# A change to a kernel

A Trainium2 kernel in Tile for eight cores. Each change is traced through the code before it is run; then its result is given, and at the end why.

## The inputs

From the reference program:

~~~python
kernel_name = 'mk_flamingo_gated_d1_seqx_r4_ce8df3'
~~~

The reference program's inputs, by name, type and shape, before any split over the cores:

~~~text
x: bfloat16 [4, 512, 512]
ctx_1024: bfloat16 [4, 512, 256]
g_xattn: bfloat16 [1]
g_ffn: bfloat16 [1]
L0_xattn_in_proj_w: bfloat16 [512, 256]
L0_xattn_conv_w: bfloat16 [512, 4]
L0_xattn_conv_b: bfloat16 [512]
L0_xattn_x_proj_w: bfloat16 [48, 512]
L0_xattn_dt_proj_w: bfloat16 [512, 16]
L0_xattn_dt_proj_b: bfloat16 [512]
L0_xattn_A_log: bfloat16 [512, 16]
L0_xattn_D: bfloat16 [512]
L0_ffn_gate_w: bfloat16 [16, 512]
L0_ffn_w13: bfloat16 [16, 704, 512]
L0_ffn_w2: bfloat16 [16, 512, 352]
L0_ffn_sw13: bfloat16 [1408, 512]
L0_ffn_sw2: bfloat16 [512, 704]
~~~

## The kernel

This version passes the check below.

~~~python
from concourse import mybir
import concourse.bass as bass
from concourse.masks import make_identity
from concourse.replica_groups import get_cc_xor_peer_info
F32 = mybir.dt.float32
BF = mybir.dt.bfloat16
I32 = mybir.dt.int32
ALU = mybir.AluOpType
AF = mybir.ActivationFunctionType
ET = mybir.EngineType
B2 = ("core_a", "core_b")
L = 128
NCH = 4
G = 8
EARLY = (8, 0, 1, 2, 3)
LATE = (4, 5, 6, 7)
ORDER = EARLY + LATE
def input_shard_spec():
    return {
        "x": (B2, None, None),
        "ctx_1024": (B2, None, None),
        "L0_xattn_dt_proj_w": ("hbm", None),
        "L0_xattn_dt_proj_b": ("hbm",),
        "L0_xattn_A_log": ("hbm", None),
        "L0_xattn_D": ("hbm",),
        "L0_ffn_w13": ("hbm", None, None),
        "L0_ffn_w2": ("hbm", None, None),
        "L0_ffn_sw2": (None, "hbm"),
    }
def kernel(tc, ins, outs):
    nc = tc.nc
    out = outs[0]
    pid = nc.partition_id()
    half = pid % 2
    own = half * 256
    oth = 256 - own
    sides = (own, oth)
    x = ins["x"]
    ctx = ins["ctx_1024"]
    w13 = ins["L0_ffn_w13"]
    w2 = ins["L0_ffn_w2"]
    sw13 = ins["L0_ffn_sw13"]
    sw2 = ins["L0_ffn_sw2"]
    inw = ins["L0_xattn_in_proj_w"]
    cwd = ins["L0_xattn_conv_w"]
    cbd = ins["L0_xattn_conv_b"]
    xpd = ins["L0_xattn_x_proj_w"]
    gw = ins["L0_ffn_gate_w"]
    ALL = [list(range(8))]
    def bcast(ap, shape):
        return ap.broadcast_to(shape)
    with tc.sbuf_pool(name="const", bufs=1) as cp, tc.sbuf_pool(name="work", bufs=2) as wp, tc.tile_pool(name="dram", bufs=1, space=bass.MemoryType.DRAM) as dp, tc.psum_pool(name="ps", bufs=1) as pb, tc.manual_schedule(engines={ET.PE, ET.DVE, ET.Activation, ET.Pool, ET.SP}):
        pro_cm = tc.sbuf_pool(name="pro", bufs=1)
        pro = pro_cm.__enter__()
        def s1tile(shape, dt):
            return pb.tile(shape, dt, name="s1", tag="s1", bufs=2)
        def gutile(shape, dt):
            return pb.tile(shape, dt, name="gu", tag="gu", bufs=4)
        cn = pro.tile([128, 4, 256], BF, name="cn")
        wn = pro.tile([128, 4, 256], BF, name="wn")
        cw = pro.tile([128, 4, 4], BF, name="cw")
        cbr = cp.tile([1, 2, 256], BF, name="cbr")
        xpn = pro.tile([48, 2, 256], BF, name="xpn")
        dtn = pro.tile([128, 2, 16], BF, name="dtn")
        dtT = cp.tile([17, 256], BF, name="dtT")
        Al = pro.tile([128, 2, 16], BF, name="Al")
        Dv = pro.tile([128, 2, 1], BF, name="Dv")
        gx = pro.tile([128, 2], BF, name="gx")
        xe = pro.tile([128, 2, 512], BF, name="xe")
        xtok = cp.tile([128, 4, 512], BF, name="xtok")
        gn = pro.tile([16, 512], BF, name="gn")
        nc.sync.dma_start(out=cn[:], in_=ctx[0, :, :].rearrange("(a p) d -> p a d", p=128))
        for i, o in enumerate(sides):
            nc.scalar.dma_start(out=wn[:, 2 * i:2 * i + 2, :], in_=inw[bass.ds(o, 256), :].rearrange("(a p) d -> p a d", p=128))
        for i, o in enumerate(sides):
            nc.gpsimd.dma_start(out=cw[:, 2 * i:2 * i + 2, :], in_=cwd[bass.ds(o, 256), :].rearrange("(a p) d -> p a d", p=128))
        nc.sync.dma_start(out=dtn[:], in_=ins["L0_xattn_dt_proj_w"][:, :].rearrange("(a p) r -> p a r", p=128))
        nc.sync.dma_start(out=Al[:], in_=ins["L0_xattn_A_log"][:, :].rearrange("(a p) r -> p a r", p=128))
        for i, o in enumerate(sides):
            nc.scalar.dma_start(out=cbr[:, i, :], in_=cbd[bass.ds(o, 256)].rearrange("(o e) -> o e", o=1))
        for i, o in enumerate(sides):
            nc.scalar.dma_start(out=xpn[:, i, :], in_=xpd[:, bass.ds(o, 256)])
        nc.sync.dma_start(out=dtT[16:17, :], in_=ins["L0_xattn_dt_proj_b"][:].rearrange("(o e) -> o e", o=1))
        nc.sync.dma_start(out=xe[:], in_=x[0, bass.ds(own, 256), :].rearrange("(a p) l -> p a l", p=128))
        nc.gpsimd.dma_start(out=gx[:, 0:1], in_=ins["g_xattn"][:].rearrange("(o e) -> o e", o=1).broadcast_to([128, 1]))
        nc.gpsimd.dma_start(out=gx[:, 1:2], in_=ins["g_ffn"][:].rearrange("(o e) -> o e", o=1).broadcast_to([128, 1]))
        nc.gpsimd.dma_start(out=Dv[:], in_=ins["L0_xattn_D"][:].rearrange("(a p o) -> p a o", p=128, o=1))
        W13 = [cp.tile([128, 4, 704], BF, name=f"w13_{e}") for e in range(9)]
        W2 = [cp.tile([128, 3, 512], BF, name=f"w2_{e}") for e in range(9)]
        def load_expert(e):
            if e < 8:
                nc.sync.dma_start_transpose(out=W13[e][:], in_=w13[e, :, :])
                s2 = w2[e, :, :]
            else:
                for i in range(2):
                    nc.sync.dma_start_transpose(out=W13[e][:, :, 352 * i:352 * i + 352], in_=sw13[bass.ds(half * 352 + 704 * i, 352), :])
                s2 = sw2[:, :]
            nc.sync.dma_start_transpose(out=W2[e][:, 0:2, :], in_=s2[:, 0:256])
            nc.sync.dma_start_transpose(out=W2[e][:, 2, :], in_=s2[:, 224:352])
        identf = pro.tile([128, 128], F32, name="identf")
        make_identity(nc, identf[:])
        ident = cp.tile([128, 128], BF, name="ident")
        nc.vector.tensor_copy(ident[:], identf[:])
        nc.gpsimd.dma_start(out=xtok[:], in_=x[0, :, :].rearrange("(a p) l -> p a l", p=128))
        nc.gpsimd.dma_start(out=gn[0:8, :], in_=gw[bass.ds(half * 8, 8), :])
        nc.gpsimd.dma_start(out=gn[8:16, :], in_=gw[bass.ds(8 - half * 8, 8), :])
        ones = cp.tile([128, 128], BF, name="ones")
        nc.vector.memset(ones[:], 1.0)
        onr = cp.tile([1, 256], BF, name="onr")
        nc.vector.memset(onr[:], 1.0)
        dta = cp.tile([17, 512], BF, name="dta")
        nc.vector.memset(dta[:], 1.0)
        xs = cp.tile([128, 4, 515], BF, name="xs")
        nc.vector.memset(xs[:, :, 0:3], 0.0)
        diag = cp.tile([128, 16, 128], BF, name="diag")
        diagD = cp.tile([128, 2, 128], BF, name="diagD")
        tg = cp.tile([128, 2], F32, name="tg")
        An = cp.tile([128, 2, 16], F32, name="An")
        hT = cp.tile([128, 2, 4, 128], BF, name="hT")
        hTf = hT[:].rearrange("p k a b -> p k (a b)")
        WT = cp.tile([128, 2, 4, 128], BF, name="WT")
        xpT = cp.tile([128, 4, 48], BF, name="xpT")
        gT = cp.tile([128, 4, 16], BF, name="gT")
        U = cp.tile([128, 4, 512], BF, name="U")
        sz = cp.tile([128, 2, 512], BF, name="sz")
        delta = cp.tile([128, 2, 512], F32, name="delta")
        du = cp.tile([128, 2, 512], BF, name="du")
        hlast = cp.tile([128, 2, 16], BF, name="hlast")
        dAs = cp.tile([128, 4, G, L], F32, name="dAs")
        fa = dAs[:].rearrange("p a g l -> p (a g l)").bitcast(BF).rearrange("p (u r f) -> p u r f", r=8, u=2)
        bcd = dp.tile([NCH, 32, L], BF, name="bcd")
        yfs = [cp.tile([128, 2, 256], BF, name=f"yf{c}") for c in range(NCH)]
        def ident_b(n):
            return ident[:].rearrange("p (o b) -> p o b", o=1).broadcast_to([128, n, 128])
        def rsqrt(v):
            ve = wp.tile([128, 1], F32, name="rq_ve")
            nc.vector.tensor_scalar(ve[:], v, 1e-5, None, ALU.add)
            y = wp.tile([128, 1], F32, name="rq_y")
            sh = wp.tile([128, 1], I32, name="rq_sh")
            nc.vector.tensor_scalar(sh[:], ve[:].bitcast(I32), 1, None, ALU.arith_shift_right)
            nc.vector.tensor_scalar(y[:].bitcast(I32), sh[:], -1.0, 1597463007.0, ALU.mult, ALU.add)
            a = wp.tile([128, 1], F32, name="rq_a")
            for _ in range(3):
                nc.vector.scalar_tensor_tensor(a[:], y[:], -0.5, y[:], ALU.mult, ALU.mult)
                nc.vector.tensor_tensor(a[:], a[:], ve[:], ALU.mult)
                nc.vector.scalar_tensor_tensor(y[:], a[:], 1.5, y[:], ALU.add, ALU.mult)
            return y
        def layernorm_stats(src):
            mv = wp.tile([128, 2], F32, name="mv")
            st = wp.tile([128, 6], F32, name="st")
            nc.vector.bn_stats(st[:], src)
            nc.vector.bn_aggr(mv[:], st[:])
            return mv, rsqrt(mv[:, 1:2])
        BC = {}
        ready = set()
        def load_bc(c):
            BC[c] = []
            for g in range(2):
                BCt = wp.tile([128, 2, G, L], BF, name="BC", bufs=4)
                nc.gpsimd.dma_start(out=BCt[:].rearrange("p s n l -> p s (n l)"), in_=bcd[c, :, :].rearrange("(o s n) l -> o s (n l)", o=1, s=2)[:, :, 1024 * g:1024 * g + 1024].broadcast_to([128, 2, 1024]))
                BC[c].append(BCt)
        def pre(cs, n, gs):
            for q in range(0, 4, gs):
                p1 = gutile([128, gs, n], F32)
                for j in range(gs):
                    for k in range(2):
                        nc.tensor.matmul(p1[:, j, :], WT[:, k, q + j, :], hTf[:, k, cs:cs + n], start=(k == 0), stop=(k == 1))
                nc.scalar.activation(xs[:, q:q + gs, 3 + cs:3 + cs + n], p1[:], AF.Copy)
                yield
                p2 = gutile([128, gs, n], F32)
                for j in range(gs):
                    eb = q + j
                    nc.tensor.matmul(p2[:, j, :], cbr[:, eb // 2, 128 * (eb % 2):128 * (eb % 2) + 128], onr[:, 0:n], start=True, stop=False)
                    for k in range(4):
                        nc.tensor.matmul(p2[:, j, :], diag[:, 4 * eb + k, :], xs[:, eb, cs + k:cs + k + n], start=False, stop=(k == 3))
                th = wp.tile([128, gs, n], F32, name="th", bufs=1)
                nc.scalar.activation(th[:], p2[:], AF.Tanh, scale=0.5)
                nc.vector.scalar_tensor_tensor(U[:, q:q + gs, cs:cs + n], th[:], 1.0, p2[:], ALU.add, ALU.mult)
                yield
            p3 = gutile([32, n], F32)
            for eb in range(4):
                nc.tensor.matmul(p3[:], xpT[:, eb, 16:48], U[:, eb, cs:cs + n], start=(eb == 0), stop=(eb == 3))
            p4 = gutile([16, n], F32)
            for eb in range(4):
                nc.tensor.matmul(p4[:], xpT[:, eb, 0:16], U[:, eb, cs:cs + n], start=(eb == 0), stop=(eb == 3))
            bc = wp.tile([32, n], BF, name="bc")
            nc.scalar.activation(bc[:], p3[:], AF.Copy)
            for c in range(cs // L, (cs + n) // L):
                nc.gpsimd.dma_start(out=bcd[c, :, :], in_=bc[:, c * L - cs:c * L - cs + L])
            nc.scalar.activation(dta[0:16, cs:cs + n], p4[:], AF.Copy)
            p5 = gutile([128, 2, n], F32)
            for eb in range(2):
                nc.tensor.matmul(p5[:, eb, :], dtT[:, 128 * eb:128 * eb + 128], dta[:, cs:cs + n], start=True, stop=True)
            t = wp.tile([128, 2, n], F32, name="sp", bufs=1)
            nc.scalar.activation(t[:], p5[:], AF.Abs)
            nc.scalar.activation(t[:], t[:], AF.Exp, scale=-1.0)
            nc.scalar.activation(t[:], t[:], AF.Ln, bias=1.0)
            yield
            nc.vector.scalar_tensor_tensor(delta[:, :, cs:cs + n], p5[:], 0.0, t[:], ALU.max, ALU.add)
            nc.vector.scalar_tensor_tensor(du[:, :, cs:cs + n], delta[:, :, cs:cs + n], 0.5, U[:, 0:2, cs:cs + n], ALU.mult, ALU.mult)
            ready.update(range(cs // L, (cs + n) // L))
            yield
        def exps(s, hf):
            c, g, eb = s // 4, s % 4 // 2, s % 2
            for j in range(4 * hf, 4 * hf + 4):
                n = g * G + j
                nc.scalar.activation(dAs[:, s % 4, j, :], delta[:, eb, c * L:c * L + L], AF.Exp, scale=An[:, eb, n:n + 1])
        def pair_allgather(cc, sem, dst, src):
            for arm in tc.SwitchCoreId([ET.Pool], n=128):
                r = arm.logical % 8
                for dx in (0, 1):
                    pi = get_cc_xor_peer_info(arm.logical, dx, node_id_4=arm.node_id_4)
                    ms = [e for e in range(16) if pi.peer_dma_mask >> e & 1]
                    take = ms[0:8] if dx == 0 else ms[-8:]
                    mask = sum(1 << e for e in take)
                    cc.remote_dma(dst[:, r % 2], src[:], remote_sem=sem, pid=pi.peer_pid, routing_id=pi.peer_routing_id, dma_engine_mask=mask)
            cc.wait_inc(sem, 16, acquire=[dst[:]])
        def scans():
            pend = []
            yp = {}
            def flush():
                for c, eb, hc, last in pend:
                    for j in range(4):
                        nc.tensor.matmul(yp[c][:, eb, :], ident[:], hc[:, j, :], start=False, stop=(last and j == 3), skip_group_check=True)
                pend.clear()
            def finish(c):
                cs = c * L
                yg = wp.tile([128, 2, L], BF, name="yg")
                nc.vector.scalar_tensor_tensor(yg[:], yp[c][:], tg[:, 0:1], sz[:, :, cs:cs + L], ALU.mult, ALU.mult)
                pt = s1tile([128, 2, 128], BF)
                for eb in range(2):
                    nc.tensor.transpose(pt[:, eb, :], yg[:, eb, :], ident[:])
                ys = wp.tile([128, 256], BF, name="ys")
                nc.scalar.activation(ys[:].rearrange("p (a b) -> p a b", a=2), pt[:], AF.Copy)
                with tc.collective(replica_groups=ALL, shared_outs=[yfs[c][:]], sems=1, alternate_barrier_sems=True) as cc:
                    pair_allgather(cc, cc.sems[0], yfs[c], ys)
            for s in range(4 * NCH):
                c, g, eb = s // 4, s % 4 // 2, s % 2
                cs = c * L
                if s % 4 == 0 and c > 0:
                    flush()
                db = wp.tile([128, G, L], BF, name="db")
                h = wp.tile([128, G, L], BF, name="h", bufs=3)
                for hf in range(2):
                    if s + 2 < 4 * NCH and (s + 2) // 4 in ready:
                        exps(s + 2, hf)
                    elif s + 2 < 4 * NCH:
                        late.append((s + 2, hf))
                    if hf == 0:
                        nc.vector.tensor_tensor(db[:], du[:, eb:eb + 1, cs:cs + L].broadcast_to([128, G, L]), BC[c][g][:, 0, :, :], ALU.mult)
                    for j in range(4 * hf, 4 * hf + 4):
                        n = g * G + j
                        init = 0.0 if c == 0 else hlast[:, eb, n:n + 1]
                        nc.vector.tensor_tensor_scan(h[:, j, :], dAs[:, s % 4, j, :], db[:, j, :], init, ALU.mult, ALU.add)
                    hx = 2 * (s % 4) + hf
                    hc = wp.tile([128, 4, L], BF, name="hc", bufs=4)
                    onv = (c > 0 and hx in (1, 2, 3)) or (c == NCH - 1 and hx == 7)
                    eng = nc.vector if onv else nc.gpsimd
                    eng.tensor_tensor(hc[:], h[:, 4 * hf:4 * hf + 4, :], BC[c][g][:, 1, 4 * hf:4 * hf + 4, :], ALU.mult)
                    if c > 0 and hx == 6 and c + 1 < NCH:
                        load_bc(c + 1)
                    if hf == 1 and c + 1 < NCH:
                        nc.gpsimd.tensor_copy(hlast[:, eb, g * G:g * G + G], h[:, :, L - 1])
                    if not (hx == 0 and c > 0):
                        flush()
                    if hx == 0:
                        if c > 0:
                            finish(c - 1)
                        yp[c] = pb.tile([128, 2, L], F32, name="yp")
                        for e2 in range(2):
                            nc.tensor.matmul(yp[c][:, e2, :], diagD[:, e2, :], U[:, e2, cs:cs + L], start=(e2 == 0), stop=False, skip_group_check=True)
                    pend.append((c, eb, hc, hx == 7))
                    yield
            flush()
            finish(NCH - 1)
            nc.gpsimd.memset(dAs[:], 0.0)
        late = []
        def moe(u, mp):
            yf = yfs[u]
            x1 = mp.tile([128, 512], F32, name="x1", bufs=2)
            nc.vector.tensor_tensor(x1[:], yf[:].rearrange("p a b -> p (a b)"), xtok[:, u, :], ALU.add)
            mv, rs = layernorm_stats(x1[:])
            hn = mp.tile([128, 512], BF, name="hn")
            nc.vector.tensor_scalar(hn[:], x1[:], mv[:, 0:1], rs[:], ALU.subtract, ALU.mult)
            pt = s1tile([128, 4, 128], BF)
            for k in range(4):
                nc.tensor.transpose(pt[:, k, :], hn[:, 128 * k:128 * k + 128], ident[:])
            hT2 = mp.tile([128, 4, L], BF, name="hT2")
            nc.scalar.activation(hT2[:], pt[:], AF.Copy)
            pl = s1tile([128, 16], F32)
            for k in range(4):
                nc.tensor.matmul(pl[:], hT2[:, k, :], gT[:, k, :], start=(k == 0), stop=(k == 3))
            xh = mp.tile([128, 512], F32, name="xh")
            nc.scalar.activation(xh[:], x1[:], AF.Copy, scale=0.5)
            t8 = mp.tile([128, 8], F32, name="t8")
            nc.vector.max(t8[:], pl[:])
            nm = mp.tile([128, 1], F32, name="nm")
            nc.vector.tensor_scalar(nm[:], t8[:, 0:1], -1.0, None, ALU.mult)
            ex = mp.tile([128, 16], F32, name="ex")
            Z = mp.tile([128, 1], F32, name="Z")
            nc.scalar.activation(ex[:], pl[:], AF.Exp, bias=nm[:], accum_out=Z[:])
            yield
            me = mp.tile([128, 16], F32, name="me")
            S = mp.tile([128, 1], F32, name="S")
            nc.vector.scalar_tensor_tensor(me[:], pl[:], t8[:, 5:6], ex[:], ALU.is_ge, ALU.mult, accum_out=S[:])
            rd = mp.tile([128, 1], F32, name="rd")
            nc.vector.scalar_tensor_tensor(rd[:], Z[:], 1e-20, S[:], ALU.mult, ALU.add)
            nc.vector.reciprocal(rd[:], rd[:])
            cm = mp.tile([128, 8], BF, name="cm")
            nc.vector.tensor_scalar(cm[:], me[:, 0:8], rd[:], None, ALU.mult)
            dg = mp.tile([128, 8, 128], BF, name="dg", bufs=1)
            nc.vector.tensor_tensor(dg[:], ident_b(8), cm[:].rearrange("p (a o) -> p a o", o=1).broadcast_to([128, 8, 128]), ALU.mult)
            cbc = mp.tile([128, 8, L], BF, name="cbc")
            for q in range(2):
                pc = s1tile([128, 4, 128], F32)
                nc.tensor.matmul(pc[:], ones[:], dg[:, 4 * q:4 * q + 4, :], start=True, stop=True)
                nc.scalar.activation(cbc[:, 4 * q:4 * q + 4, :], pc[:], AF.Copy)
            yield
            state = {}
            def second(idx):
                e, act = state.pop(idx)
                if idx == 0:
                    state["acc"] = pb.tile([128, 512], F32, name="acc")
                for k in range(3):
                    nc.tensor.matmul(state["acc"][:], act[:, k, :], W2[e][:, k, :], start=(idx == 0 and k == 0), stop=(idx == 8 and k == 2))
            for idx, e in enumerate(ORDER):
                pg = gutile([128, 3, L], F32)
                pu = gutile([128, 3, L], F32)
                for t, base in ((pg, 0), (pu, 352)):
                    for m, i0 in enumerate((0, 128, 224)):
                        for k in range(4):
                            nc.tensor.matmul(t[:, m, :], W13[e][:, k, base + i0:base + i0 + 128], hT2[:, k, :], start=(k == 0), stop=(k == 3))
                th = mp.tile([128, 3, L], BF, name="tht")
                nc.scalar.activation(th[:], pg[:], AF.Tanh, scale=0.5)
                us = mp.tile([128, 3, L], BF, name="us")
                nc.scalar.activation(us[:], pu[:], AF.Copy)
                s = mp.tile([128, 3, L], BF, name="s")
                nc.vector.scalar_tensor_tensor(s[:], th[:], 1.0, pg[:], ALU.add, ALU.mult)
                if e < 8:
                    nc.vector.tensor_tensor(s[:], s[:], cbc[:, e:e + 1, :].broadcast_to([128, 3, L]), ALU.mult)
                act = mp.tile([128, 3, L], BF, name="act")
                nc.vector.tensor_tensor(act[:], s[:], us[:], ALU.mult)
                state[idx] = (e, act)
                if idx > 0:
                    second(idx - 1)
                yield
            second(8)
            part = mp.tile([128, 512], BF, name="part", bufs=3)
            nc.vector.scalar_tensor_tensor(part[:], state["acc"][:], tg[:, 1:2], xh[:], ALU.mult, ALU.add)
            parts[u] = part
        parts = {}
        def send_to_root(cc, sem, dst, src):
            for arm in tc.SwitchCoreId([ET.Pool], n=128):
                r = arm.logical % 8
                base = arm.logical - r
                pi = get_cc_xor_peer_info(arm.logical, r, node_id_4=arm.node_id_4)
                cc.remote_dma(dst[:, r], src[:], remote_sem=sem, pid=pi.peer_pid, routing_id=pi.peer_routing_id, dma_engine_mask=pi.peer_dma_mask)
                if r == 0:
                    total = sum(get_cc_xor_peer_info(base + q, q, node_id_4=arm.node_id_4).peer_dma_mask.bit_count() for q in range(8))
                    cc.wait_inc(sem, total, acquire=[dst])
        def final(us, mp):
            with tc.collective(replica_groups=ALL, shared_outs=[fa[:, i] for i in range(len(us))], sems=len(us), alternate_barrier_sems=True) as cc:
                for i, u in enumerate(us):
                    send_to_root(cc, cc.sems[i], fa[:, i], parts[u])
            for i, u in enumerate(us):
                fo = mp.tile([128, 4, 512], BF, name="fo", bufs=1)
                pv = fa[:, i].rearrange("p (b h) f -> p b h f", h=2)
                nc.vector.tensor_tensor(fo[:], pv[:, :, 0, :], pv[:, :, 1, :], ALU.add)
                nc.sync.dma_start(out=out[:, u * L:u * L + L, :].rearrange("b p f -> p b f"), in_=fo[:])
        for k in range(2):
            t = gutile([128, 4, 128], BF)
            for lb in range(4):
                nc.tensor.transpose(t[:, lb, :], cn[:, lb, 128 * k:128 * k + 128], ident[:])
            nc.vector.tensor_copy(hT[:, k, :, :], t[:])
        for k in range(2):
            t = gutile([128, 4, 128], BF)
            for eb in range(4):
                nc.tensor.transpose(t[:, eb, :], wn[:, eb, 128 * k:128 * k + 128], ident[:])
            nc.scalar.activation(WT[:, k, :, :], t[:], AF.Copy)
        nc.vector.tensor_tensor(diag[:].rearrange("p (e k) b -> p e k b", k=4), ident[:].rearrange("p (o q b) -> p o q b", o=1, q=1).broadcast_to([128, 4, 4, 128]), cw[:].rearrange("p e (k o) -> p e k o", o=1).broadcast_to([128, 4, 4, 128]), ALU.mult)
        for e in EARLY:
            load_expert(e)
        pA = pre(0, 128, 4)
        next(pA)
        t = s1tile([128, 4, 48], BF)
        for k in range(4):
            nc.tensor.transpose(t[:, k, :], xpn[:, k // 2, 128 * (k % 2):128 * (k % 2) + 128], ident[0:48, 0:48])
        nc.vector.tensor_scalar(xpT[:], t[:], 0.5, None, ALU.mult)
        t = s1tile([16, 2, 128], BF)
        for k in range(2):
            nc.tensor.transpose(t[:, k, :], dtn[:, k, :], ident[:])
        nc.vector.tensor_copy(dtT[0:16, :].rearrange("p (a b) -> p a b", a=2), t[:])
        nc.scalar.activation(An[:], Al[:], AF.Exp)
        nc.vector.tensor_scalar(An[:], An[:], -1.0, None, ALU.mult)
        next(pA)
        next(pA)
        load_bc(0)
        next(pA)
        exps(0, 0)
        exps(0, 1)
        exps(1, 0)
        exps(1, 1)
        zs = []
        for eb in range(2):
            mv, rs = layernorm_stats(xe[:, eb, :])
            z = pro.tile([128, 512], F32, name="z", bufs=2)
            nc.vector.tensor_scalar(z[:], xe[:, eb, :], mv[:, 0:1], rs[:], ALU.subtract, ALU.mult)
            zs.append(z)
        Dvf = pro.tile([128, 2], F32, name="Dvf")
        nc.vector.tensor_scalar(Dvf[:], Dv[:, :, 0], 0.5, None, ALU.mult)
        for eb in range(2):
            nc.vector.tensor_scalar(diagD[:, eb, :], ident[:], Dvf[:, eb:eb + 1], None, ALU.mult)
        nc.scalar.activation(tg[:], gx[:], AF.Tanh)
        ths = []
        for eb in range(2):
            th = pro.tile([128, 512], BF, name="thz", bufs=2)
            nc.scalar.activation(th[:], zs[eb][:], AF.Tanh, scale=0.5)
            ths.append(th)
        S = scans()
        pB = pre(128, 128, 4)
        pC = pre(256, 256, 2)
        def catch_up():
            keep = []
            for s, hf in late:
                if s // 4 in ready:
                    exps(s, hf)
                else:
                    keep.append((s, hf))
            late[:] = keep
        next(S)
        nc.vector.tensor_scalar(tg[:], tg[:], 0.5, None, ALU.mult)
        for eb in range(2):
            nc.vector.scalar_tensor_tensor(sz[:, eb, :], ths[eb][:], 1.0, zs[eb][:], ALU.add, ALU.mult)
        t = s1tile([128, 4, 16], BF)
        for k in range(4):
            nc.tensor.transpose(t[:, k, :], gn[:, 128 * k:128 * k + 128], ident[0:16, 0:16])
        nc.scalar.activation(gT[:], t[:], AF.Copy)
        for _ in range(7):
            next(pB, None)
            catch_up()
            next(S)
        for _ in pB:
            pass
        load_bc(1)
        catch_up()
        for e in EARLY:
            nc.gpsimd.memset(W2[e][0:32, 2, :], 0.0)
        pro_cm.__exit__(None, None, None)
        with tc.sbuf_pool(name="moew", bufs=2) as mp:
            next(S)
            for e in LATE:
                load_expert(e)
            for _ in range(5):
                next(pC, None)
                catch_up()
                next(S)
            for e in LATE:
                nc.gpsimd.memset(W2[e][0:32, 2, :], 0.0)
            heads = {}
            def head(u):
                heads[u] = moe(u, mp)
                next(heads[u])
                return heads[u]
            head(0)
            next(heads[0])
            alive = True
            for u in range(NCH):
                for idx in range(9):
                    next(heads[u])
                    for _ in pC:
                        break
                    catch_up()
                    if alive:
                        alive = next(S, "end") != "end"
                    if idx == 5 and u + 1 < NCH:
                        head(u + 1)
                    if idx == 6 and u + 1 < NCH:
                        next(heads[u + 1])
                next(heads[u], None)
                if u == 2:
                    final((0, 1), mp)
            final((2, 3), mp)
~~~

## The check

Each version is built for the chip and then run in the instruction-level simulator with its race detector on. The run must end, and the outputs must be finite and agree with the reference within bounds. A version can fail by a data race, a semaphore race, a deadlock, NaN or inf, wrong values, a read of memory that it has not written, or a refusal by the build. The simulator fills memory that was never written with NaN and refuses most reads of bytes that still belong to an earlier tile. Tile gives a tile its slot at its first write; tiles of one tag take their slots in the order in which the code first writes them, while other ready work may be reordered; a deadlock over slots is found when the kernel is built.

## Change 1, to the kernel above

~~~diff
--- before.py
+++ after.py
@@ -56,6 +56,12 @@
             return pb.tile(shape, dt, name="s1", tag="s1", bufs=2)
         def gutile(shape, dt):
             return pb.tile(shape, dt, name="gu", tag="gu", bufs=4)
+        identf = pro.tile([128, 128], F32, name="identf")
+        make_identity(nc, identf[:])
+        ident = cp.tile([128, 128], BF, name="ident")
+        nc.vector.tensor_copy(ident[:], identf[:])
+        warm = pro.tile([128, 1], F32, name="warm")
+        nc.scalar.activation(warm[:], identf[:, 0:1], AF.Tanh)
         cn = pro.tile([128, 4, 256], BF, name="cn")
         wn = pro.tile([128, 4, 256], BF, name="wn")
         cw = pro.tile([128, 4, 4], BF, name="cw")
@@ -97,10 +103,6 @@
                 s2 = sw2[:, :]
             nc.sync.dma_start_transpose(out=W2[e][:, 0:2, :], in_=s2[:, 0:256])
             nc.sync.dma_start_transpose(out=W2[e][:, 2, :], in_=s2[:, 224:352])
-        identf = pro.tile([128, 128], F32, name="identf")
-        make_identity(nc, identf[:])
-        ident = cp.tile([128, 128], BF, name="ident")
-        nc.vector.tensor_copy(ident[:], identf[:])
         nc.gpsimd.dma_start(out=xtok[:], in_=x[0, :, :].rearrange("(a p) l -> p a l", p=128))
         nc.gpsimd.dma_start(out=gn[0:8, :], in_=gw[bass.ds(half * 8, 8), :])
         nc.gpsimd.dma_start(out=gn[8:16, :], in_=gw[bass.ds(8 - half * 8, 8), :])
@@ -132,33 +134,57 @@
         yfs = [cp.tile([128, 2, 256], BF, name=f"yf{c}") for c in range(NCH)]
         def ident_b(n):
             return ident[:].rearrange("p (o b) -> p o b", o=1).broadcast_to([128, n, 128])
-        def rsqrt(v):
-            ve = wp.tile([128, 1], F32, name="rq_ve")
-            nc.vector.tensor_scalar(ve[:], v, 1e-5, None, ALU.add)
-            y = wp.tile([128, 1], F32, name="rq_y")
-            sh = wp.tile([128, 1], I32, name="rq_sh")
-            nc.vector.tensor_scalar(sh[:], ve[:].bitcast(I32), 1, None, ALU.arith_shift_right)
-            nc.vector.tensor_scalar(y[:].bitcast(I32), sh[:], -1.0, 1597463007.0, ALU.mult, ALU.add)
-            a = wp.tile([128, 1], F32, name="rq_a")
+        def ln_stats_ops(srcs, res, pool):
+            n = len(srcs)
+            mv = pool.tile([128, n, 2], F32, name="mv")
+            sts = [pool.tile([128, 6], F32, name=f"st{i}") for i in range(n)]
+            ve = pool.tile([128, n], F32, name="rq_ve")
+            hv = pool.tile([128, n], F32, name="rq_hv")
+            sh = pool.tile([128, n], I32, name="rq_sh")
+            y = pool.tile([128, n], F32, name="rq_y")
+            a = pool.tile([128, n], F32, name="rq_a")
+            ops = []
+            for i in range(n):
+                ops.append(lambda i=i: nc.vector.bn_stats(sts[i][:], srcs[i]))
+            for i in range(n):
+                ops.append(lambda i=i: nc.vector.bn_aggr(mv[:, i, :], sts[i][:]))
+            ops.append(lambda: nc.vector.tensor_scalar(ve[:], mv[:, :, 1], 1e-5, None, ALU.add))
+            ops.append(lambda: nc.vector.tensor_scalar(sh[:], ve[:].bitcast(I32), 1, None, ALU.arith_shift_right))
+            ops.append(lambda: nc.vector.tensor_scalar(hv[:], ve[:], -0.5, None, ALU.mult))
+            ops.append(lambda: nc.vector.tensor_scalar(y[:].bitcast(I32), sh[:], -1.0, 1597463007.0, ALU.mult, ALU.add))
             for _ in range(3):
-                nc.vector.scalar_tensor_tensor(a[:], y[:], -0.5, y[:], ALU.mult, ALU.mult)
-                nc.vector.tensor_tensor(a[:], a[:], ve[:], ALU.mult)
-                nc.vector.scalar_tensor_tensor(y[:], a[:], 1.5, y[:], ALU.add, ALU.mult)
-            return y
-        def layernorm_stats(src):
-            mv = wp.tile([128, 2], F32, name="mv")
-            st = wp.tile([128, 6], F32, name="st")
-            nc.vector.bn_stats(st[:], src)
-            nc.vector.bn_aggr(mv[:], st[:])
-            return mv, rsqrt(mv[:, 1:2])
+                ops.append(lambda: nc.vector.tensor_tensor(a[:], y[:], y[:], ALU.mult))
+                ops.append(lambda: nc.vector.tensor_tensor(a[:], a[:], hv[:], ALU.mult))
+                ops.append(lambda: nc.vector.scalar_tensor_tensor(y[:], a[:], 1.5, y[:], ALU.add, ALU.mult))
+            res.append((mv, y))
+            return ops
         BC = {}
         ready = set()
+        bcs = {}
+        fill = []
+        def pop_fill(k=1):
+            for _ in range(k):
+                if fill:
+                    fill.pop(0)()
+        def bc_dma(c, g):
+            BCt = wp.tile([128, 2, G, L], BF, name="BC", bufs=4)
+            nc.gpsimd.dma_start(out=BCt[:].rearrange("p s n l -> p s (n l)"), in_=bcd[c, :, :].rearrange("(o s n) l -> o s (n l)", o=1, s=2)[:, :, 1024 * g:1024 * g + 1024].broadcast_to([128, 2, 1024]))
+            return BCt
+        def bc_pe(c, g):
+            BCt = wp.tile([128, 2, G, L], BF, name="BC", bufs=4)
+            for sd in range(2):
+                for q in range(2):
+                    p = gutile([128, 4, L], F32)
+                    for j in range(4):
+                        row = 16 * sd + g * G + 4 * q + j
+                        nc.tensor.matmul(p[:, j, :], ident[0:32, row:row + 1].broadcast_to([32, 128]), bcs[c][:, 0:L], start=True, stop=True)
+                    if sd == 0:
+                        nc.vector.tensor_copy(BCt[:, sd, 4 * q:4 * q + 4, :], p[:])
+                    else:
+                        nc.scalar.activation(BCt[:, sd, 4 * q:4 * q + 4, :], p[:], AF.Copy)
+            return BCt
         def load_bc(c):
-            BC[c] = []
-            for g in range(2):
-                BCt = wp.tile([128, 2, G, L], BF, name="BC", bufs=4)
-                nc.gpsimd.dma_start(out=BCt[:].rearrange("p s n l -> p s (n l)"), in_=bcd[c, :, :].rearrange("(o s n) l -> o s (n l)", o=1, s=2)[:, :, 1024 * g:1024 * g + 1024].broadcast_to([128, 2, 1024]))
-                BC[c].append(BCt)
+            BC[c] = [bc_dma(c, 0), bc_dma(c, 1)]
         def pre(cs, n, gs):
             for q in range(0, 4, gs):
                 p1 = gutile([128, gs, n], F32)
@@ -175,22 +201,25 @@
                         nc.tensor.matmul(p2[:, j, :], diag[:, 4 * eb + k, :], xs[:, eb, cs + k:cs + k + n], start=False, stop=(k == 3))
                 th = wp.tile([128, gs, n], F32, name="th", bufs=1)
                 nc.scalar.activation(th[:], p2[:], AF.Tanh, scale=0.5)
+                yield
                 nc.vector.scalar_tensor_tensor(U[:, q:q + gs, cs:cs + n], th[:], 1.0, p2[:], ALU.add, ALU.mult)
-                yield
+            yield
+            p4 = gutile([16, n], F32)
+            for eb in range(4):
+                nc.tensor.matmul(p4[:], xpT[:, eb, 0:16], U[:, eb, cs:cs + n], start=(eb == 0), stop=(eb == 3))
             p3 = gutile([32, n], F32)
             for eb in range(4):
                 nc.tensor.matmul(p3[:], xpT[:, eb, 16:48], U[:, eb, cs:cs + n], start=(eb == 0), stop=(eb == 3))
-            p4 = gutile([16, n], F32)
-            for eb in range(4):
-                nc.tensor.matmul(p4[:], xpT[:, eb, 0:16], U[:, eb, cs:cs + n], start=(eb == 0), stop=(eb == 3))
+            nc.scalar.activation(dta[0:16, cs:cs + n], p4[:], AF.Copy)
             bc = wp.tile([32, n], BF, name="bc")
             nc.scalar.activation(bc[:], p3[:], AF.Copy)
-            for c in range(cs // L, (cs + n) // L):
-                nc.gpsimd.dma_start(out=bcd[c, :, :], in_=bc[:, c * L - cs:c * L - cs + L])
-            nc.scalar.activation(dta[0:16, cs:cs + n], p4[:], AF.Copy)
+            bcs[cs // L] = bc
             p5 = gutile([128, 2, n], F32)
             for eb in range(2):
                 nc.tensor.matmul(p5[:, eb, :], dtT[:, 128 * eb:128 * eb + 128], dta[:, cs:cs + n], start=True, stop=True)
+            for c in range(cs // L, (cs + n) // L):
+                nc.gpsimd.dma_start(out=bcd[c, :, :], in_=bc[:, c * L - cs:c * L - cs + L])
+            yield
             t = wp.tile([128, 2, n], F32, name="sp", bufs=1)
             nc.scalar.activation(t[:], p5[:], AF.Abs)
             nc.scalar.activation(t[:], t[:], AF.Exp, scale=-1.0)
@@ -205,7 +234,7 @@
             for j in range(4 * hf, 4 * hf + 4):
                 n = g * G + j
                 nc.scalar.activation(dAs[:, s % 4, j, :], delta[:, eb, c * L:c * L + L], AF.Exp, scale=An[:, eb, n:n + 1])
-        def pair_allgather(cc, sem, dst, src):
+        def send_pair(cc, sem, dst, src):
             for arm in tc.SwitchCoreId([ET.Pool], n=128):
                 r = arm.logical % 8
                 for dx in (0, 1):
@@ -214,102 +243,126 @@
                     take = ms[0:8] if dx == 0 else ms[-8:]
                     mask = sum(1 << e for e in take)
                     cc.remote_dma(dst[:, r % 2], src[:], remote_sem=sem, pid=pi.peer_pid, routing_id=pi.peer_routing_id, dma_engine_mask=mask)
-            cc.wait_inc(sem, 16, acquire=[dst[:]])
         def scans():
             pend = []
             yp = {}
-            def flush():
-                for c, eb, hc, last in pend:
+            st = {}
+            def flush(keep=0):
+                while len(pend) > keep:
+                    c, eb, hc, last = pend.pop(0)
                     for j in range(4):
                         nc.tensor.matmul(yp[c][:, eb, :], ident[:], hc[:, j, :], start=False, stop=(last and j == 3), skip_group_check=True)
-                pend.clear()
-            def finish(c):
+            def open_exchange(c):
+                st["cm"] = tc.collective(replica_groups=ALL, shared_outs=[yfs[c][:]], sems=1, alternate_barrier_sems=True)
+                st["cc"] = st["cm"].__enter__()
+            def gate(c):
                 cs = c * L
-                yg = wp.tile([128, 2, L], BF, name="yg")
-                nc.vector.scalar_tensor_tensor(yg[:], yp[c][:], tg[:, 0:1], sz[:, :, cs:cs + L], ALU.mult, ALU.mult)
+                st["yg"] = wp.tile([128, 2, L], BF, name="yg")
+                nc.vector.scalar_tensor_tensor(st["yg"][:], yp[c][:], tg[:, 0:1], sz[:, :, cs:cs + L], ALU.mult, ALU.mult)
+            def send(c):
                 pt = s1tile([128, 2, 128], BF)
                 for eb in range(2):
-                    nc.tensor.transpose(pt[:, eb, :], yg[:, eb, :], ident[:])
+                    nc.tensor.transpose(pt[:, eb, :], st["yg"][:, eb, :], ident[:])
                 ys = wp.tile([128, 256], BF, name="ys")
                 nc.scalar.activation(ys[:].rearrange("p (a b) -> p a b", a=2), pt[:], AF.Copy)
-                with tc.collective(replica_groups=ALL, shared_outs=[yfs[c][:]], sems=1, alternate_barrier_sems=True) as cc:
-                    pair_allgather(cc, cc.sems[0], yfs[c], ys)
+                send_pair(st["cc"], st["cc"].sems[0], yfs[c], ys)
+            def close_exchange(c):
+                st["cc"].wait_inc(st["cc"].sems[0], 16, acquire=[yfs[c][:]])
+                st["cm"].__exit__(None, None, None)
+                if c == 0:
+                    for e in LATE:
+                        load_expert(e)
             for s in range(4 * NCH):
                 c, g, eb = s // 4, s % 4 // 2, s % 2
                 cs = c * L
-                if s % 4 == 0 and c > 0:
-                    flush()
                 db = wp.tile([128, G, L], BF, name="db")
                 h = wp.tile([128, G, L], BF, name="h", bufs=3)
                 for hf in range(2):
+                    hx = 2 * (s % 4) + hf
                     if s + 2 < 4 * NCH and (s + 2) // 4 in ready:
                         exps(s + 2, hf)
                     elif s + 2 < 4 * NCH:
                         late.append((s + 2, hf))
                     if hf == 0:
                         nc.vector.tensor_tensor(db[:], du[:, eb:eb + 1, cs:cs + L].broadcast_to([128, G, L]), BC[c][g][:, 0, :, :], ALU.mult)
+                    if hx == 1 and c > 0:
+                        send(c - 1)
                     for j in range(4 * hf, 4 * hf + 4):
                         n = g * G + j
                         init = 0.0 if c == 0 else hlast[:, eb, n:n + 1]
                         nc.vector.tensor_tensor_scan(h[:, j, :], dAs[:, s % 4, j, :], db[:, j, :], init, ALU.mult, ALU.add)
-                    hx = 2 * (s % 4) + hf
+                        pop_fill()
                     hc = wp.tile([128, 4, L], BF, name="hc", bufs=4)
-                    onv = (c > 0 and hx in (1, 2, 3)) or (c == NCH - 1 and hx == 7)
-                    eng = nc.vector if onv else nc.gpsimd
+                    eng = nc.vector if c == NCH - 1 and hx == 7 else nc.gpsimd
                     eng.tensor_tensor(hc[:], h[:, 4 * hf:4 * hf + 4, :], BC[c][g][:, 1, 4 * hf:4 * hf + 4, :], ALU.mult)
+                    if c > 0 and hx == 3:
+                        close_exchange(c - 1)
+                    if hx == 6:
+                        open_exchange(c)
                     if c > 0 and hx == 6 and c + 1 < NCH:
                         load_bc(c + 1)
                     if hf == 1 and c + 1 < NCH:
                         nc.gpsimd.tensor_copy(hlast[:, eb, g * G:g * G + G], h[:, :, L - 1])
-                    if not (hx == 0 and c > 0):
-                        flush()
+                    pend.append((c, eb, hc, hx == 7))
                     if hx == 0:
+                        flush(1)
                         if c > 0:
-                            finish(c - 1)
+                            gate(c - 1)
                         yp[c] = pb.tile([128, 2, L], F32, name="yp")
                         for e2 in range(2):
                             nc.tensor.matmul(yp[c][:, e2, :], diagD[:, e2, :], U[:, e2, cs:cs + L], start=(e2 == 0), stop=False, skip_group_check=True)
-                    pend.append((c, eb, hc, hx == 7))
+                    else:
+                        flush(2)
                     yield
             flush()
-            finish(NCH - 1)
+            gate(NCH - 1)
+            send(NCH - 1)
+            close_exchange(NCH - 1)
             nc.gpsimd.memset(dAs[:], 0.0)
         late = []
         def moe(u, mp):
             yf = yfs[u]
             x1 = mp.tile([128, 512], F32, name="x1", bufs=2)
-            nc.vector.tensor_tensor(x1[:], yf[:].rearrange("p a b -> p (a b)"), xtok[:, u, :], ALU.add)
-            mv, rs = layernorm_stats(x1[:])
             hn = mp.tile([128, 512], BF, name="hn")
-            nc.vector.tensor_scalar(hn[:], x1[:], mv[:, 0:1], rs[:], ALU.subtract, ALU.mult)
+            res = []
+            ops = ln_stats_ops([x1[:]], res, mp)
+            (mv, rs), = res
+            fill.append(lambda: nc.vector.tensor_tensor(x1[:], yf[:].rearrange("p a b -> p (a b)"), xtok[:, u, :], ALU.add))
+            fill.extend(ops)
+            fill.append(lambda: nc.vector.tensor_scalar(hn[:], x1[:], mv[:, 0, 0:1], rs[:], ALU.subtract, ALU.mult))
+            yield
+            pop_fill(99)
             pt = s1tile([128, 4, 128], BF)
             for k in range(4):
                 nc.tensor.transpose(pt[:, k, :], hn[:, 128 * k:128 * k + 128], ident[:])
             hT2 = mp.tile([128, 4, L], BF, name="hT2")
             nc.scalar.activation(hT2[:], pt[:], AF.Copy)
+            xh = mp.tile([128, 512], F32, name="xh")
+            nc.scalar.activation(xh[:], x1[:], AF.Copy, scale=0.5)
+            yield
             pl = s1tile([128, 16], F32)
             for k in range(4):
                 nc.tensor.matmul(pl[:], hT2[:, k, :], gT[:, k, :], start=(k == 0), stop=(k == 3))
-            xh = mp.tile([128, 512], F32, name="xh")
-            nc.scalar.activation(xh[:], x1[:], AF.Copy, scale=0.5)
             t8 = mp.tile([128, 8], F32, name="t8")
-            nc.vector.max(t8[:], pl[:])
             nm = mp.tile([128, 1], F32, name="nm")
-            nc.vector.tensor_scalar(nm[:], t8[:, 0:1], -1.0, None, ALU.mult)
             ex = mp.tile([128, 16], F32, name="ex")
             Z = mp.tile([128, 1], F32, name="Z")
+            nc.vector.max(t8[:], pl[:])
+            nc.vector.tensor_scalar(nm[:], t8[:, 0:1], -1.0, None, ALU.mult)
             nc.scalar.activation(ex[:], pl[:], AF.Exp, bias=nm[:], accum_out=Z[:])
             yield
             me = mp.tile([128, 16], F32, name="me")
             S = mp.tile([128, 1], F32, name="S")
-            nc.vector.scalar_tensor_tensor(me[:], pl[:], t8[:, 5:6], ex[:], ALU.is_ge, ALU.mult, accum_out=S[:])
             rd = mp.tile([128, 1], F32, name="rd")
-            nc.vector.scalar_tensor_tensor(rd[:], Z[:], 1e-20, S[:], ALU.mult, ALU.add)
-            nc.vector.reciprocal(rd[:], rd[:])
             cm = mp.tile([128, 8], BF, name="cm")
-            nc.vector.tensor_scalar(cm[:], me[:, 0:8], rd[:], None, ALU.mult)
             dg = mp.tile([128, 8, 128], BF, name="dg", bufs=1)
-            nc.vector.tensor_tensor(dg[:], ident_b(8), cm[:].rearrange("p (a o) -> p a o", o=1).broadcast_to([128, 8, 128]), ALU.mult)
+            fill.append(lambda: nc.vector.scalar_tensor_tensor(me[:], pl[:], t8[:, 5:6], ex[:], ALU.is_ge, ALU.mult, accum_out=S[:]))
+            fill.append(lambda: nc.vector.scalar_tensor_tensor(rd[:], Z[:], 1e-20, S[:], ALU.mult, ALU.add))
+            fill.append(lambda: nc.vector.reciprocal(rd[:], rd[:]))
+            fill.append(lambda: nc.vector.tensor_scalar(cm[:], me[:, 0:8], rd[:], None, ALU.mult))
+            fill.append(lambda: nc.vector.tensor_tensor(dg[:], ident_b(8), cm[:].rearrange("p (a o) -> p a o", o=1).broadcast_to([128, 8, 128]), ALU.mult))
+            yield
+            pop_fill(99)
             cbc = mp.tile([128, 8, L], BF, name="cbc")
             for q in range(2):
                 pc = s1tile([128, 4, 128], F32)
@@ -367,19 +420,26 @@
                 pv = fa[:, i].rearrange("p (b h) f -> p b h f", h=2)
                 nc.vector.tensor_tensor(fo[:], pv[:, :, 0, :], pv[:, :, 1, :], ALU.add)
                 nc.sync.dma_start(out=out[:, u * L:u * L + L, :].rearrange("b p f -> p b f"), in_=fo[:])
+        for e in EARLY:
+            load_expert(e)
         for k in range(2):
             t = gutile([128, 4, 128], BF)
             for lb in range(4):
                 nc.tensor.transpose(t[:, lb, :], cn[:, lb, 128 * k:128 * k + 128], ident[:])
-            nc.vector.tensor_copy(hT[:, k, :, :], t[:])
+            if k == 0:
+                nc.vector.tensor_copy(hT[:, k, :, :], t[:])
+            else:
+                nc.scalar.activation(hT[:, k, :, :], t[:], AF.Copy)
         for k in range(2):
             t = gutile([128, 4, 128], BF)
             for eb in range(4):
                 nc.tensor.transpose(t[:, eb, :], wn[:, eb, 128 * k:128 * k + 128], ident[:])
-            nc.scalar.activation(WT[:, k, :, :], t[:], AF.Copy)
-        nc.vector.tensor_tensor(diag[:].rearrange("p (e k) b -> p e k b", k=4), ident[:].rearrange("p (o q b) -> p o q b", o=1, q=1).broadcast_to([128, 4, 4, 128]), cw[:].rearrange("p e (k o) -> p e k o", o=1).broadcast_to([128, 4, 4, 128]), ALU.mult)
-        for e in EARLY:
-            load_expert(e)
+            if k == 0:
+                nc.vector.tensor_copy(WT[:, k, :, :], t[:])
+            else:
+                nc.scalar.activation(WT[:, k, :, :], t[:], AF.Copy)
+        for eb in range(4):
+            nc.vector.tensor_tensor(diag[:, 4 * eb:4 * eb + 4, :], ident_b(4), cw[:, eb, :].rearrange("p (k o) -> p k o", o=1).broadcast_to([128, 4, 128]), ALU.mult)
         pA = pre(0, 128, 4)
         next(pA)
         t = s1tile([128, 4, 48], BF)
@@ -393,29 +453,30 @@
         nc.scalar.activation(An[:], Al[:], AF.Exp)
         nc.vector.tensor_scalar(An[:], An[:], -1.0, None, ALU.mult)
         next(pA)
+        nc.scalar.activation(tg[:], gx[:], AF.Tanh)
         next(pA)
-        load_bc(0)
+        res = []
+        for op in ln_stats_ops([xe[:, 0, :], xe[:, 1, :]], res, pro):
+            op()
+        next(pA)
+        BC[0] = [bc_pe(0, 0), bc_dma(0, 1)]
+        next(pA)
+        (mvz, rsz), = res
+        zs = []
+        for eb in range(2):
+            z = pro.tile([128, 512], F32, name="z", bufs=2)
+            nc.vector.tensor_scalar(z[:], xe[:, eb, :], mvz[:, eb, 0:1], rsz[:, eb:eb + 1], ALU.subtract, ALU.mult)
+            zs.append(z)
         next(pA)
         exps(0, 0)
         exps(0, 1)
         exps(1, 0)
         exps(1, 1)
-        zs = []
-        for eb in range(2):
-            mv, rs = layernorm_stats(xe[:, eb, :])
-            z = pro.tile([128, 512], F32, name="z", bufs=2)
-            nc.vector.tensor_scalar(z[:], xe[:, eb, :], mv[:, 0:1], rs[:], ALU.subtract, ALU.mult)
-            zs.append(z)
         Dvf = pro.tile([128, 2], F32, name="Dvf")
         nc.vector.tensor_scalar(Dvf[:], Dv[:, :, 0], 0.5, None, ALU.mult)
         for eb in range(2):
             nc.vector.tensor_scalar(diagD[:, eb, :], ident[:], Dvf[:, eb:eb + 1], None, ALU.mult)
-        nc.scalar.activation(tg[:], gx[:], AF.Tanh)
         ths = []
-        for eb in range(2):
-            th = pro.tile([128, 512], BF, name="thz", bufs=2)
-            nc.scalar.activation(th[:], zs[eb][:], AF.Tanh, scale=0.5)
-            ths.append(th)
         S = scans()
         pB = pre(128, 128, 4)
         pC = pre(256, 256, 2)
@@ -427,55 +488,55 @@
                 else:
                     keep.append((s, hf))
             late[:] = keep
-        next(S)
         nc.vector.tensor_scalar(tg[:], tg[:], 0.5, None, ALU.mult)
-        for eb in range(2):
-            nc.vector.scalar_tensor_tensor(sz[:, eb, :], ths[eb][:], 1.0, zs[eb][:], ALU.add, ALU.mult)
         t = s1tile([128, 4, 16], BF)
         for k in range(4):
             nc.tensor.transpose(t[:, k, :], gn[:, 128 * k:128 * k + 128], ident[0:16, 0:16])
         nc.scalar.activation(gT[:], t[:], AF.Copy)
-        for _ in range(7):
+        for i in range(8):
             next(pB, None)
+            if i == 2:
+                for eb in range(2):
+                    th = pro.tile([128, 512], BF, name="thz", bufs=2)
+                    nc.scalar.activation(th[:], zs[eb][:], AF.Tanh, scale=0.5)
+                    ths.append(th)
+            if i == 4:
+                for eb in range(2):
+                    nc.vector.scalar_tensor_tensor(sz[:, eb, :], ths[eb][:], 1.0, zs[eb][:], ALU.add, ALU.mult)
+            if i == 5:
+                load_bc(1)
             catch_up()
             next(S)
-        for _ in pB:
-            pass
-        load_bc(1)
-        catch_up()
         for e in EARLY:
             nc.gpsimd.memset(W2[e][0:32, 2, :], 0.0)
         pro_cm.__exit__(None, None, None)
         with tc.sbuf_pool(name="moew", bufs=2) as mp:
-            next(S)
-            for e in LATE:
-                load_expert(e)
-            for _ in range(5):
+            heads = {}
+            for i in range(8):
                 next(pC, None)
                 catch_up()
+                if i == 4:
+                    heads[0] = moe(0, mp)
+                if i >= 4:
+                    next(heads[0])
                 next(S)
             for e in LATE:
                 nc.gpsimd.memset(W2[e][0:32, 2, :], 0.0)
-            heads = {}
-            def head(u):
-                heads[u] = moe(u, mp)
-                next(heads[u])
-                return heads[u]
-            head(0)
             next(heads[0])
             alive = True
             for u in range(NCH):
                 for idx in range(9):
                     next(heads[u])
-                    for _ in pC:
-                        break
+                    if idx == 4 and u + 1 < NCH:
+                        heads[u + 1] = moe(u + 1, mp)
+                    if 4 <= idx <= 8 and u + 1 < NCH:
+                        next(heads[u + 1], None)
+                        if not alive:
+                            pop_fill(99)
+                    next(pC, None)
                     catch_up()
                     if alive:
                         alive = next(S, "end") != "end"
-                    if idx == 5 and u + 1 < NCH:
-                        head(u + 1)
-                    if idx == 6 and u + 1 < NCH:
-                        next(heads[u + 1])
                 next(heads[u], None)
                 if u == 2:
                     final((0, 1), mp)
~~~

### Trace

1. Diff, in order.
 - `identf`/`ident` move to the top; new `warm` [128,1] in `pro`.
 - `rsqrt`/`layernorm_stats` become `ln_stats_ops`, a list of closures over tiles of a passed pool; `fill`/`pop_fill` queue DVE ops.
 - `bc_pe` builds one BC tile through PE and tag `gu`; `bcs` keeps `bc`.
 - `pre`: yields move, p4 comes before p3, and the `bcd` store follows p5.
 - Exchange is split into `open_exchange`, `gate`, `send`, `close_exchange`; LATE loads move into `close_exchange(0)`.
 - `flush(keep)`; `hc` is nearly always on Pool.
 - `moe` has five stages with deferred DVE ops; EARLY loads, evacuations, `diag`, z path and driver loops are reordered.

2. `warm` reads `identf[:, 0:1]`, which `make_identity` filled above. Nothing reads `warm`. `ident` precedes every transpose. `diag` for eb: `ident_b(4)` [128,4,128] times `cw[:, eb, :]` viewed [128,4,1] broadcast; four slices of 4 cover 16. Closed.

3. `ln_stats_ops` arithmetic: hv = -0.5·ve, a = y·y·hv, y = (a+1.5)·y. That is the old Newton step. For n=2, `mv[:, :, 1]` is [128,2], and z uses `mvz[:, eb, 0:1]` and `rsz[:, eb:eb + 1]`. `lambda i=i` binds the index. Closed.

4. Yields of `pre`. With gs=4: y1 xs, y2 tanh, y3 U, y4 p4/p3/p5/bcd, y5 Ln, y6 delta and `ready`. The prologue calls `next(pA)` six times. xpT and dtT are emitted after the first, before y4 needs them; `BC[0]` follows y4, where `bcs[0]` and `bcd[0]` are written; `exps(0,0)` follows y6. Six calls match six yields.

5. `bc_pe(0,0)`: row = 16·sd + 4q + j, so 0..7 and 16..23. Stationary is `ident[0:32, row:row+1]` broadcast to [32,128], moving is `bcs[0]` [32,128], both bf16 on partitions 0–31; out[m,l] = bc[row,l]. p is 4·128·4 = 2048 bytes, one bank. Does each start=True destroy its neighbour? The Trainium skill's PSUM page says first_mm clears bits over the bank, not data, and each of these groups is a single matmul, so nothing pending is lost. Closed.

6. Slots of `gu` there: p5 of pA stays live from y4 to y6, while four p tiles are written. If slots rotated rigidly, p4, p3, p5, then p0..p3 would put p3 on p5's slot, and ACT's copy of p3 precedes the Abs that frees p5. Does that lock? Slots come from a free pool at first write; p4 and p3 are read by ACT before, and p0 and p1 by DVE copies that depend on nothing later. With p5 holding one of four, three circulate. No cycle follows under that rule.

7. First S loop, i=0..7 (c=0, hx=i). pB reaches y4 at i=3 (bcd[1]), y6 at i=5. `load_bc(1)` at i=5 comes after the store. `exps(4,0)`, deferred at i=4, is caught up at i=5. sz is written at i=4 from ths (i=2); its first reader is `gate(0)` at c=1. BC's four slots: (0,0),(0,1),(1,0),(1,1). Closed.

8. Second loop, c=1. pC, gs=2: y1..y4 in the q loop, y5 U, y6 bcd, y7, y8 ready. `load_bc(2)` at hx=6 follows y6 at i=5. Late exps for s=8 and 9 run at i=7, before s=8. They write dAs slots 0 and 1, last read by s=4 and 5. `load_bc(3)` at c=2 uses bcd[3], from the same y6. Closed.

9. `pend`: at hx=0 the current hc is appended, then `flush(1)` leaves only it, so all eight entries of c-1 are in yp before `gate(c-1)`, with the stop on hx=7. yp[c] is written after the gate; bufs=1 just waits for DVE. Elsewhere two entries stay, so at most three of four hc slots are live. Final `flush()` empties it. Closed.

10. Exchange c: open at c,hx=6; send at c+1,hx=1; wait and exit at c+1,hx=3. The next open is three steps later, so two never overlap. The last one: open at c=3,hx=6, closed after the loop. Sem target 16 is unchanged with the same two 8-engine sends. Every core runs this same order, and Pool's wait comes after its own sends, so no core waits before feeding its peer.

11. Transposes against remote writes: the Trainium skill's hang page names these as a hang when in flight together. LATE loads are traced after exit of exchange 0 and before open of exchange 1; EARLY before all. None sits inside an open collective, and Tile serializes transposes against remote sends. Pool's LATE memsets wait only for local transposes. W2 rows 0:32 are zeroed after the load and before idx≥5 uses them. Closed.

12. Deferred `moe` ops. moe(0) stage 1 at i=4 (hx=4) queues x1, 15 stats ops, and hn: 17. yf[0] was acquired at hx=3. Four pop in S at i=4; i=5 does `pop_fill(99)` before the transposes of hn. Stage 4 queues me..dg, flushed by stage 5 before `pc` reads dg. Five nexts (i=4..7 plus one), then nine experts. For u=0: moe(1) at idx 4 is c=2,hx=4, after close(1). For u=1: step 29 is c=3,hx=5, after close(2). S ends at step 32 (u=1, idx 7), closing exchange 3 before moe(3) at u=2. Leftover queue entries are drained by the next stage. Closed.

13. Tag `s1`, bufs 2: pl lives idx 6–8. The only send in such a span is send(3) at step 32, which takes the other slot and depends on nothing that reads pl. mp tags: xh[u+1] is written at idx 5 with xh[u] live, two slots. Closed.

14. Space: the stats tiles move from `wp` to `mp`/`pro`, a few dozen bytes each; const ≈132 KB, work ≈38 KB, moew ≈32 KB, so ≈203 KB against about 212,800 bytes. Room of about 10 KB remains.

15. Final: `dAs` memset stays after `close_exchange(3)` and precedes `final` at u=2; fa's remote writes have the same order as before.

16. Weighing: no missing producer, no overlapping exchange. The riskiest new access is x1's deferred read of yf, closed by `wait_inc(..., acquire=[yfs[c][:]])` at hx=3, before the append at hx≥4. Residual doubt lies in the slots during `bc_pe` and in the collective held open across a pool exit. A pass is expected.

Verdict before the run: it passes the check (chance of passing: 77 in 100).

### Result

The version passed the check.

## Why change 1 passed

A near version read memory that it had not written, or went out of bounds:

~~~text
concourse.bass_interp.WorkerFailure: Worker process crashed during simulation: 1 (exit code 1), 2 (exit code 1), 3 (exit code 1), 4 (exit code 1), 5 (exit code 1), 6 (exit code 1), 7 (exit code 1), 8 (exit code 1)
Worker 1 raised RuntimeError: Attempt to read data for sbuf tensor yf1_200 (id: 59) accessed memory that's uninitialized
(The other workers' errors are in this exception's `raised`, and on stderr.)
~~~

From that version to this one:

~~~diff
--- before.py
+++ after.py
@@ -528,7 +528,7 @@
                 for idx in range(9):
                     next(heads[u])
-                    if idx == 3 and u + 1 < NCH:
+                    if idx == 4 and u + 1 < NCH:
                         heads[u + 1] = moe(u + 1, mp)
-                    if 3 <= idx <= 7 and u + 1 < NCH:
+                    if 4 <= idx <= 8 and u + 1 < NCH:
                         next(heads[u + 1], None)
                         if not alive:
~~~

The change is easiest to break where `moe` puts its read of `yf` into `fill`, to be issued later inside `scans`. By the settled rule for `cc.wait_inc`, the call by default only declares a count. Of this core's reads and writes of buffers in `acquire=`, only those traced after it wait for it. So the `x1` add must be traced after `close_exchange(u)`.

For u=0 the driver's idx equals hx of c=2. `close_exchange(1)` stands at hx 3, behind that trip's four scans, each followed by `pop_fill()`. `if idx == 4 and u + 1 < NCH:` queues the add one trip later, so it pops at hx 4, behind the wait.

The near version has `idx == 3`. The add is queued just before the hx 3 trip and pops after its first scan, before `close_exchange(1)`. Only the `remote_dma` sends of `send_pair` fill `yfs[1]`, and the `wait_inc` that orders reads behind them is not yet traced, so nothing orders that read, and the message names `yf1_200` as uninitialized.

The other heads have the margin either way: `moe(0)` is made at i 4 of c=1, after `close_exchange(0)`; at idx 3 `moe(2)` would be made at hx 4 of c=3, after `close_exchange(2)`; `moe(3)` starts after `S` has ended.

On a chip. No chip run of this version is shown, and a pass in the simulator leaves that open.

The trace in hindsight. The forecast was right. Step 12 decided it, with "moe(1) at idx 4 is c=2,hx=4, after close(1)"; step 16 names the same access, and the near run shows a margin of one trip.

Step 10 is false in "Pool's wait comes after its own sends": `wait_inc` by default executes nothing on Pool; this core's later reads and writes of `yfs[c]` wait.

Step 6 is false in "the Abs that frees p5": `delta`'s `scalar_tensor_tensor` reads `p5` afterwards and is its last reader.

The pass settles both doubts of step 16: the `gu` slots around `bc_pe`, and exchange 0 held open across `pro_cm.__exit__`. Step 6 rested on the stated slot rule.

To carry over. When reads of a remotely written buffer are deferred through a queue, find the trip in which each one is popped and check that it is traced after the `wait_inc` that acquires the buffer, for every head separately.
